# A change to a kernel

A Trainium2 kernel in raw Bass. Each change is traced through the code before it is run; then its result is given, and at the end why.

## The inputs

From the reference program:

~~~python
kernel_name = 'mk_gps_d1_gnn_r8_cc8d86'
~~~

The reference program's inputs, by name, type and shape:

~~~text
x: float32 [1250, 512]
src: int32 [41250]
dst: int32 [41250]
L0_gnn_lin_W: float32 [512, 512]
L0_gnn_lin_b: float32 [512]
L0_gnn_lin_a: float32 [512]
L0_gnn_conv_W1: float32 [2, 512, 512]
L0_gnn_conv_b1: float32 [2, 512]
L0_gnn_conv_a: float32 [2]
L0_gnn_conv_W2: float32 [2, 512, 512]
L0_gnn_conv_b2: float32 [2, 512]
L0_gnn_bn_gamma: float32 [2, 512]
L0_gnn_bn_beta: float32 [2, 512]
L0_mix_w_qkv: float32 [512, 1536]
L0_mix_w_out: float32 [512, 512]
L0_mix_b_out: float32 [512]
L0_mix_ln_scale: float32 [512]
L0_ffn_gfc1_w: float32 [512, 512]
L0_ffn_gfc1_b: float32 [512]
L0_ffn_gfc2_w: float32 [8, 512]
L0_ffn_gfc2_b: float32 [8]
L0_ffn_W1: float32 [256, 512]
L0_ffn_b1: float32 [256]
L0_ffn_W2: float32 [512, 256]
L0_ffn_b2: float32 [512]
L0_ffn_ln_g: float32 [512]
L0_ffn_ln_b: float32 [512]
L0_ffn_tv_W1: float32 [8, 256, 512]
L0_ffn_tv_b1: float32 [8, 256]
L0_ffn_tv_W2: float32 [8, 512, 256]
L0_ffn_tv_b2: float32 [8, 512]
L0_ffn_tv_ln_g: float32 [8, 512]
L0_ffn_tv_ln_b: float32 [8, 512]
~~~

## The kernel

This version passes the check below. Parts that the changes do not touch are left out, as marked.

~~~python
from contextlib import ExitStack
import concourse.bass as bass
from concourse import mybir
F32 = mybir.dt.float32
F16 = mybir.dt.float16
I32 = mybir.dt.int32
ALU = mybir.AluOpType
ACT = mybir.ActivationFunctionType
AX = mybir.AxisListType
N, D, H, F, E, L, EDGES = 1250, 512, 8, 256, 8, 2, 41250
DH = D // H
P = 125
T = N // P
P16 = P // 16 * 16
POOL_NORM = 2
KB = D // 128
FB = F // 128
CH = 2 * P
J = N // CH
COLS = EDGES // P
WIN = 50
NWIN = N // WIN
# ... lines 23 to 28 left out
WK = T * WIN
OH_S, OH_D = WC * 128, WC * SPAN
OHS = 2 * (OH_S + OH_D)
HT = T // 2
# ... lines 33 to 39 stand in the diff
COL = {}
for _name, _n in (("lin_b", 4), ("lin_a", 4), ("b1", 8), ("b2", 8), ("gamma", 8), ("beta", 8), ("conv_a", 2),
                  ("gfc1_b", 4), ("ffn_b1", 2), ("tv_b1", 16), ("gfc2_b", 8), ("gfc2_bc", 1)):
    COL[_name] = (sum(n for _, n in COL.values()), _n)
NCOL = sum(n for _, n in COL.values())
WEIGHTS = ["lin", "up0", "k", "q", "v", "out", "down0", "up1", "down1", "gate"]
SLOTS = 3
AT_ONCE = 5
PE_EXPERTS = 4
PE_SHARE = (4, 3, 4, 3)
# ... lines 50 to 55 stand in the diff
    QV += [("v", _t)] + ([("q", Q_FIRST + _t)] if Q_FIRST + _t < T else [])
# ... lines 57 to 71 stand in the diff
        if name == phase:
            return total
        if (who is None or by == who) and (hi or not high):
            total += uses
    raise KeyError(phase)
UNITS = [(0, 1), (2, 3), (4, 5), (6, 7), (8,), (9,)]
# ... lines 78 to 81 left out
def first_window(phase):
    at = 0
    for name, n in WINDOWS.items():
        if name == phase:
            return at
# ... lines 87 to 93 stand in the diff
    with ExitStack() as ctx:
        def sb(name, shape, dt=F32):
            return ctx.enter_context(nc.sbuf_tensor(name, shape, dt))
        def sem(name):
            return ctx.enter_context(nc.semaphore(name))
        ps = ctx.enter_context(nc.psum_tensor("ps", [128, 8, 512], F32))
        def bank(family, slot):
            if family == "t":
                return ps[:, slot, 0:CH]
            return ps[:, {"z": 0, "n": 0, "x": 4, "y": 6}[family] + slot, :]
        x = sb("x", [P, T, D])
        r1 = sb("r1", [128, T * D])
        r2 = sb("r2", [128, T * D])
        r3 = sb("r3", [128, T * D])
        late = sb("late", [128, 2 * T * D + N * T // 2])
        r4, r5 = late[:, 0:T * D], late[:, T * D:2 * T * D]
# ... lines 110 to 112 left out
        def nat16(r):
            return r[0:P].bitcast(F16).rearrange("p (h t c) -> p h t c", h=2, t=T)
        def tr32(r):
            return r[:, 0:KB * N].rearrange("p (k n) -> p k n", k=KB)
        def tr16(r, blocks=KB):
            return r[:, 0:blocks * N].bitcast(F16).rearrange("p (h k n) -> p h k n", h=2, k=blocks)
        xn_nat, xn_t = nat32(r5), tr16(r1)
        lin_t, in_t = tr32(r3), tr16(r4)
        u_nat = [nat16(r2), nat16(r3)]
        gnn_t = tr32(r2)
# ... lines 123 to 129 stand in the diff
        hid_t = tr16(r2, FB)
        centred = nat32(r1)
        squares = r4[0:P, 0:2 * D].rearrange("p (b c) -> p b c", b=2)
        tv = late[:, 0:2 * E * KB * F].rearrange("p (w e n) -> p w e n", w=2, e=E)
        stage = sb("stage", [128, KB * D])
        wm32 = stage[:, :].rearrange("p (w n) -> p w n", w=2)
        wslot = sb("wslot", [128, SLOTS, 2, KB, D], F16)
# ... lines 137 to 139 left out
        assert WEIGHTS.index("gate") % SLOTS == 0
        ohs = sb("ohs", [128, OHS], F16)
# ... lines 142 to 154 left out
        rows = sb("rows", [P, 2, D])
# ... lines 156 to 172 left out
        stat = sb("stat", [128, KB * J * 6])
# ... lines 174 to 210 left out
        got_x = [sem(f"got_x{i}") for i in range(HT)]
        got_tvrow, got_wm, got_tv, got_ln = sem("got_tvrow"), sem("got_wm"), sem("got_tv"), sem("got_ln")
        stored = sem("stored")
        full = {f: sem(f"{f}_full") for f in USES}
        high = {f: sem(f"{f}_high") for f in USES}
        free = {(f, e): sem(f"{f}_free_{e}") for f in USES for e in ("act", "dve")}
# ... lines 217 to 221 left out
        dve_step, pool_step = sems("dve_step", "pool_step")
# ... lines 223 to 228 left out
        var_ready, std_ready, norm_ready, ln_done = sems("var_ready", "std_ready", "norm_ready", "ln_done")
        v_high, k_max, k_exp, q_exp, q_rec, q_soft, mixed = sems("v_high", "k_max", "k_exp", "q_exp", "q_rec", "q_soft", "mixed")
# ... lines 231 to 238 left out
        def wait_full(eng, family, phase, i):
            eng.wait_ge(full[family], before(family, phase) + i + 1)
        def wait_high(eng, family, phase, i):
            eng.wait_ge(high[family], before(family, phase, high=True) + i + 1)
        def wait_done(eng, family, phase, n):
            who = entry(family, phase)[2]
            eng.wait_ge(free[family, who], RING[family] + before(family, phase, who) + n)
        def wait_bank(pe, family, phase, i, slot):
            names = [u[0] for u in USES[family]]
            _, _, who, _ = entry(family, phase)
            pe.wait_ge(free[family, who], before(family, phase, who) + i + 1)
            if names.index(phase):
                last, uses, by, _ = USES[family][names.index(phase) - 1]
                if by != who:
                    pe.wait_ge(free[family, by], before(family, last, by) + uses + slot + 1)
            if phase in BANKS_FROM:
                source, last, uses = BANKS_FROM[phase]
                if slot < min(RING[family], RING[source]):
                    wait_done(pe, source, last, uses + slot)
# ... lines 258 to 311 left out
        def _(pe):
# ... lines 313 to 319 left out
            def window(phase, i):
# ... lines 321 to 323 left out
                _, at = nc.values_load_multi_w_load_instructions(
# ... lines 325 to 333 left out
            def passes(out, stat_, mov, blocks, start=True, stop=True, ready=None):
                n = 0
                for b in range(blocks):
                    if ready:
                        ready(b)
                    for hs, hm in ((0, 0), (0, 1), (1, 0)):
                        last = nc.tensor.matmul(out, stat_(hs, b), mov(hm, b), start=start and n == 0,
                                                stop=stop and n == 3 * blocks - 1)
                        n += 1
                return last
            def product(phase, i, slot, w, m, mov, chunk):
                wait_bank(pe, "t", phase, i, slot)
                passes(bank("t", slot), lambda h, b: w[:, h, b, m * 128:(m + 1) * 128],
                       lambda h, b: mov[:, h, b, chunk], KB).then_inc(full["t"], 1)
# ... lines 348 to 355 left out
            def natural_tile(family, phase, mov, w, t, use):
                slot = use % RING[family]
                wait_bank(pe, family, phase, use, slot)
                passes(bank(family, slot)[0:P, :], lambda h, b: mov[:, h, b, t * P:(t + 1) * P], lambda h, b: w[:, h, b, :], KB
                       ).then_inc(full[family], 1)
            def natural(phase, mov, w, blocks=KB, ready=None, bias=None):
                with pe.Fori(0, HT) as i:
                    if ready:
                        ready(i)
                    for c in range(2):
# ... lines 366 to 368 left out
                        passes(bank("n", c)[0:P, :], lambda h, b: mov[:, h, b, bass.ts(2 * i + c, P)],
                               lambda h, b: w[:, h, b, :], blocks, start=not bias).then_inc(full["n"], 1)
            def up_tile(layer, t):
# ... lines 372 to 375 left out
                passes(bank("x", t % 2)[0:P, :], lambda h, b: in_t[:, h, b, t * P:(t + 1) * P],
                       lambda h, b: weight(f"up{layer}")[:, h, b, :], KB, ready=ready).then_inc(full["x"], 1)
            def flip_tile_to_t(family, phase, src, t):
# ... lines 379 to 382 left out
                mm_.then_inc(full[family], 1)
            def flip_tile_to_nat(family, phase, src, t, ready=None):
# ... lines 385 to 390 left out
                mm_.then_inc(full[family], 1)
# ... lines 392 to 397 left out
            for j in range(J):
                wait_done(pe, "x", "xn", 2 * j + 2)
# ... lines 400 to 404 left out
            wait_weight(pe, "up0")
# ... lines 406 to 432 left out
            wait_done(pe, "z", "qv", 2 * T)
            wait_done(pe, "x", "kn", T)
            for b in range(2):
                wait_bank(pe, "z", "ctx", b, 2 + b)
                for q in range(2):
                    part = slice((2 * b + q) * 128, (2 * b + q + 1) * 128)
# ... lines 439 to 444 stand in the diff
            flip_q(0)
            flip_q(1)
            wait_weight(pe, "out")
            for p in range(KB):
                wait_done(pe, "z", "ctx", p // 2 + 1)
                wait_bank(pe, "n", "m", p, p % 2)
                passes(bank("n", p % 2), lambda h, b: ctx16[:, h, p, :], lambda h, b: weight("out")[:, h, p, :], 1
                       ).then_inc(full["n"], 1)
                if p == 1:
                    window("ctx", 0)
# ... lines 455 to 470 stand in the diff
                for h in tiles:
                    for p in range(2):
                        last = nc.tensor.matmul(bank("t", m), u_nat[layer][:, p, h, m * 128:(m + 1) * 128], counts(h)[:, chunk],
                                                start=(start and h == 0 and p == 0), stop=(stop and h == tiles[-1] and p == 1))
                return last
            def gather(layer, general):
                def chunk_sums(j, chunk, tiles):
                    for m in range(KB):
# ... lines 479 to 483 left out
                        last.then_inc(full["t"], 1)
                if layer:
                    chunk_sums(0, slice(0, CH), [T - 1])
                with pe.Fori(layer, J) as j:
                    chunk_sums(j, bass.ts(j, CH), range(T))
            def layers(general):
                for layer in range(L):
                    if layer == 0:
# ... lines 492 to 497 stand in the diff
                                up_tile(1, t)
                            if t >= 2:
                                wait_done(pe, "x", "up1", t - 1)
                                for m in range(KB if t < T + 1 else 0):
                                    if t == 2:
                                        wait_bank(pe, "t", "agg1", m, m)
                                    add_tiles(1, m, [t - 2], lambda h: adj[:, h], slice(0, CH), start=True)
# ... lines 505 to 526 left out
            for r in range(2):
                wait_bank(pe, "x", "rows", r, r)
                nc.tensor.matmul(bank("x", r)[0:P, :], ones[0:E, 0:P], tvrow[:, r, :], start=True, stop=True
                                 ).then_inc(full["x"], 1)
            wait_weight(pe, "gate")
            for g in range(HT + 2):
                for t in (2 * g, 2 * g + 1):
                    if g < HT:
                        flip_tile_to_nat("y", "gnn", gnn_t, t, lambda m: pe.wait_ge(layer_out, KB * g + m + 1))
# ... lines 536 to 539 left out
                if g >= 2:
                    wait_done(pe, "x", "x2", 2 * g - 2)
# ... lines 542 to 544 left out
            nc.tensor.matmul(bank("x", 0)[:, 0:E], ones[:, :], g_part[:, :], start=True, stop=True).then_inc(full["x"], 1)
            wait_bank(pe, "x", "g", 1, 1)
            nc.tensor.matmul(bank("x", 1)[0:E, 0:P], g_part[:, :], ones[:, 0:P], start=True, stop=True).then_inc(full["x"], 1)
# ... lines 548 to 559 left out
            wait_done(pe, "y", "gnn", T)
# ... lines 561 to 573 left out
            natural("ffn2", hid_t, w2m, blocks=FB, ready=lambda i: pe.wait_ge(tmp_free, KB + 2 * KB * J + J + i + 1),
# ... lines 575 to 579 left out
        def _(act):
            nc.scalar.preload_act_table(ACT.Sqrt)
            def scale_weight(name):
                i = WEIGHTS.index(name)
                act.wait_ge(got_w, 16 * (i + 1))
                nc.scalar.activation(stage[:, :], stage[:, :], ACT.Copy, scale=S_W).then_inc(w_scaled, 1)
# ... lines 586 to 602 left out
            def deviations(lo, hi, turn, rows_=P, scaled=0):
                act.wait_ge(var_ready, turn + 1)
                nc.scalar.activation(std[0:rows_, lo:hi], mv[0:rows_, lo:hi, 1], ACT.Sqrt,
                                     bias=eps[0:rows_, scaled:scaled + 1], scale=S_X ** -2 if scaled == 1 else 1.0
                                     ).then_inc(std_ready, 1)
            def high_tile_nat(family, phase, dst, scale, t, slot):
                wait_full(act, family, phase, t)
                nc.scalar.activation(dst[:, 0, t, :], bank(family, slot)[0:P, :], ACT.Copy, scale=scale
                                     ).then_inc(high[family], 1)
# ... lines 612 to 620 stand in the diff
                act.wait_ge(got_w, 16)
                nc.scalar.activation(quarter(wslot[:, 0, 0].rearrange("p k n -> p (k n)"), m), quarter(stage[:, :], m), ACT.Copy,
                                     scale=S_W).then_inc(lin_high, 1)
            def lin_blocks(j, blocks):
                chunk = slice(j * CH, (j + 1) * CH)
                for m in blocks:
# ... lines 627 to 629 left out
                    nc.scalar.activation(lin_neg[:, m, :], bank("t", m), ACT.Relu, bias=lin_minus[:, m:m + 1], scale=-1 / S_W)
                    nc.scalar.activation(lin_t[:, m, chunk], bank("t", m), ACT.Relu, bias=lin_bias[:, m:m + 1], scale=1 / S_W
                                         ).then_inc(free["t", "act"], 1)
            def high_in(j, blocks):
                chunk = slice(j * CH, (j + 1) * CH)
                for m in blocks:
                    act.wait_ge(lin_out, KB * j + m + 1)
                    nc.scalar.activation(in_t[:, 0, m, chunk], lin_t[:, m, chunk], ACT.Copy).then_inc(in_high, 1)
            def normalize_pair(g):
                act.wait_ge(norm_ready, TURN["xn"] + g + 1)
# ... lines 640 to 645 left out
                high_tile_t("xn", xn_t, t)
# ... lines 647 to 659 left out
                        high_tile_t("xn", xn_t, t)
# ... lines 661 to 685 left out
            for i, (kind, t) in enumerate(QV):
                if kind == "q":
# ... lines 688 to 690 left out
                    wait_done(act, "z", "qv", i + 1)
                    nc.scalar.activation(q_nat[:, t, :], q_nat[:, t, :], ACT.Exp, scale=S_XW).then_inc(q_exp, 1)
# ... lines 693 to 696 left out
                else:
                    wait_full(act, "z", "qv", i)
                    nc.scalar.activation(v_nat[:, 0, t, :], bank("z", i % 4)[0:P, :], ACT.Copy, scale=1 / S_W).then_inc(v_high, 1)
# ... lines 700 to 705 left out
            for b in range(2):
                wait_full(act, "z", "ctx", b)
                for hh in range(2):
                    part = slice(hh * DH, hh * DH + DH)
                    last = nc.scalar.activation(ctx16[part, 0, 2 * b:2 * b + 2, part],
# ... lines 711 to 729 stand in the diff
                    high_weight("up1")
                if t in (4, 5):
                    (scale_weight if t == 4 else high_weight)("down1")
            act.wait_ge(rare_ready, 1)
# ... lines 734 to 741 left out
            def product_out(layer, j, m):
                wait_full(act, "t", f"agg{layer}", KB * j + m)
                act.wait_ge(tmp_free, KB * (J * layer + j) + m + 1)
                nc.scalar.activation(act_tmp[:, m, :], bank("t", m), ACT.Identity, bias=bias_a[:, KB * layer + m:KB * layer + m + 1],
                                     scale=S_H / S_X).then_inc(free["t", "act"], 1)
            def top(layer, j, m):
                act.wait_ge(prelu_out, KB * (J * layer + j) + m + 1)
                nc.scalar.activation(a_t[:, 0, m, j * CH:(j + 1) * CH], act_tmp[:, m, :], ACT.Copy).then_inc(hid_high, 1)
# ... lines 750 to 755 left out
            def hidden(i):
                m, j = divmod(i, J)
                wait_full(act, "t", "ffn1", i)
                act.wait_ge(tmp_free, 2 * KB * J + i + 1)
                for out in (hid_t[:, 0, m, j * CH:(j + 1) * CH], act_tmp[:, i % KB, :]):
                    last = nc.scalar.activation(out, bank("t", i % KB), ACT.Relu, bias=b1m[:, m:m + 1], scale=1 / S_W)
                last.then_inc(free["t", "act"], 1)
            def relu_chunk(layer, chunk, lo=0, hi=KB):
                for m in range(lo, hi):
                    nc.scalar.activation(gnn_t[:, m, chunk], gnn_t[:, m, chunk], ACT.Relu, bias=bn_shift[:, m:m + 1],
                                         scale=bn_scale[:, m:m + 1]).then_inc(layer_out, 1)
            def high_in1(j, lo=0, hi=KB):
                chunk = slice(j * CH, (j + 1) * CH)
                for m in range(lo, hi):
                    nc.scalar.activation(in_t[:, 0, m, chunk], gnn_t[:, m, chunk], ACT.Relu, bias=bn_shift[:, m:m + 1],
                                         scale=bn_scale[:, m:m + 1]).then_inc(in_high, 1)
            for layer in range(L):
# ... lines 773 to 779 stand in the diff
                            normalize(mix_nat, mix_nat, t)
                def down_out(j, m):
                    wait_full(act, "t", f"down{layer}", KB * j + m)
                    nc.scalar.activation(gnn_t[:, m, j * CH:(j + 1) * CH], bank("t", m), ACT.Identity,
                                         bias=col("b2", KB * layer + m), scale=1 / (S_W * S_H)).then_inc(free["t", "act"], 1)
# ... lines 785 to 798 stand in the diff
                down_out(J - 1, KB - 1)
                act.wait_ge(norm_ready, turn + 1)
                if layer:
                    relu_chunk(layer, slice(0, CH), 0, KB - 1)
                else:
                    high_in1(0, 0, KB - 1)
                deviations(KB - 1, KB, turn + 1, rows_=128)
                act.wait_ge(norm_ready, turn + 2)
                if layer:
# ... lines 808 to 818 stand in the diff
                for m in range(KB):
                    wait_full(act, "t", "gate", KB * j + m)
                    nc.scalar.activation(bank("t", m), bank("t", m), ACT.Relu, bias=col("gfc1_b", m), scale=S_XW,
                                         accum_out=gsum[:, m, j:j + 1]).then_inc(free["t", "act"], 1)
            for g in range(HT + 2):
                if g + 1 < HT:
                    relu_chunk(L - 1, slice((g + 1) * CH, (g + 2) * CH))
                if g < HT:
                    deviations(2 * g, 2 * g + 2, TURN["x2"] + g, scaled=1)
                if 1 <= g <= HT:
                    for t in (2 * g - 2, 2 * g - 1):
                        high_tile_t("x2", x2_t, t)
                if g < HT:
                    act.wait_ge(norm_ready, TURN["x2"] + g + 1)
# ... lines 833 to 837 left out
            for k in range(PE_EXPERTS):
                e = E - PE_EXPERTS + k
                nc.scalar.activation(g_diag[:, k, :], ident[:, :], ACT.Copy, scale=gcol[:, e:e + 1]).then_inc(diag_ready, 1)
            def high_w1(part):
                act.wait_ge(merged, merged_at(part))
                columns = slice(part * 128, (part + 1) * 128)
                nc.scalar.activation(w1m[:, 0, :, columns], wm32[:, 0, :].rearrange("p (k f) -> p k f", k=KB)[:, :, columns],
                                     ACT.Copy, scale=S_W).then_inc(wm_high, 1)
            def high_w2(h):
                act.wait_ge(merged, merged_at(FB + h))
                part = slice(h * D, (h + 1) * D)
                nc.scalar.activation(wm16[:, 1, 0, part], wm32[:, 1, part], ACT.Copy, scale=S_W).then_inc(wm_high, 1)
# ... lines 850 to 857 left out
            def scale_unit(u):
                for t in UNITS[u]:
                    if pool_adds(t):
                        act.wait_ge(centre_done, t + 1)
                        act.wait_ge(norm_ready, TURN["out"] + u + 1)
                        nc.scalar.activation(centred[:, t, :], centred[:, t, :], ACT.Copy, scale=rstd[0:P, t:t + 1]
                                             ).then_inc(ln_done, 1)
            for u, tiles in enumerate(UNITS):
# ... lines 866 to 871 left out
                part = slice(tiles[0], tiles[-1] + 1)
                nc.scalar.activation(std[0:P, part], row_square[:, part], ACT.Sqrt, bias=eps[0:P, 2:3], scale=1 / D
                                     ).then_inc(std_ready, 1)
# ... lines 875 to 877 left out
        def _(dve):
            steps = [0]
            def then(ins):
                ins.then_inc(dve_step, 1)
                steps[0] += 1
                dve.wait_ge(dve_step, steps[0])
            column = []
            def first_columns(w):
                _, at = nc.values_load_multi_w_load_instructions(
# ... lines 887 to 889 left out
            def window(phase, i):
                w = first_window(phase) + i
                slot, at = w % 2, column[w]
# ... lines 893 to 915 left out
            def low_tile_nat(family, phase, dst, scale, t, slot):
                wait_high(dve, family, phase, t)
                low(dst[:, 1, t, :], bank(family, slot)[0:P, :], dst[:, 0, t, :], scale).then_inc(free[family, "dve"], 1)
            def aggregate(lo, hi):
                for t_ in range(lo, hi):
                    last = nc.vector.bn_aggr(mv[0:P, t_, :], stat[0:P, 6 * t_:6 * t_ + 6])
                last.then_inc(var_ready, 1)
            def normalizer(lo, hi, turn):
                dve.wait_ge(std_ready, turn + 1)
                then(nc.vector.reciprocal(rstd[0:P, lo:hi], std[0:P, lo:hi]))
                nc.vector.scalar_tensor_tensor(shift[0:P, lo:hi], mv[0:P, lo:hi, 0], -1.0, rstd[0:P, lo:hi], ALU.mult,
                                               ALU.mult).then_inc(norm_ready, 1)
            def pair_statistics(src, g):
                for t in (2 * g, 2 * g + 1):
# ... lines 930 to 938 stand in the diff
                dve.wait_ge(w_high, 1)
                return low(quarter(wslot[:, 1, 1].rearrange("p k n -> p (k n)"), m), quarter(stage[:, :], m),
                           quarter(wslot[:, 1, 0].rearrange("p k n -> p (k n)"), m), S_W)
            def deviation_of(g):
                dve.wait_ge(got_x[g], 32)
                pair_statistics(x, g)
            def reciprocal_of(g):
                if g < POOL_NORM:
                    normalizer(2 * g, 2 * g + 2, TURN["xn"] + g)
                else:
                    dve.wait_ge(std_ready, TURN["xn"] + g + 1)
                    nc.vector.reciprocal(rstd[0:P, 2 * g:2 * g + 2], std[0:P, 2 * g:2 * g + 2]).then_inc(norm_ready, 1)
# ... lines 951 to 956 left out
                    low_tile_t("xn", xn_t, t)
# ... lines 958 to 962 left out
            def lin_chunk(j):
                chunk = slice(j * CH, (j + 1) * CH)
                for m in range(KB):
                    wait_done(dve, "t", "lin", KB * j + m + 1)
                    nc.vector.scalar_tensor_tensor(lin_t[:, m, chunk], lin_neg[:, m, :], lin_minus[:, KB + m:KB + m + 1],
                                                   lin_t[:, m, chunk], ALU.mult, ALU.add).then_inc(lin_out, 1)
# ... lines 969 to 984 left out
            nc.vector.tensor_scalar(lin_bias[:, :], col("lin_b", 0, KB), S_X, None, ALU.mult).then_inc(lin_neg_ready, 1)
# ... lines 986 to 1011 left out
            nc.vector.tensor_scalar(first[:, 1:2], first[:, 1:2], -1.0, 0.0, ALU.add, ALU.max).then_inc(firsts, 1)
            nc.vector.tensor_scalar(tile_i, ints[:, 0, :], 1 / P, -0.496, ALU.mult, ALU.add).then_inc(dve_step, 1)
# ... lines 1014 to 1017 left out
            nc.vector.scalar_tensor_tensor(src_tile, src_tile, float(P), tile_i, ALU.is_ge, ALU.add).then_inc(dve_step, 1)
# ... lines 1019 to 1038 left out
            for j in range(J):
                for m in range(KB):
# ... lines 1041 to 1044 left out
                    nc.vector.tensor_scalar(k_t[:, m, j * CH:(j + 1) * CH], bank("t", m), S_XW, None, ALU.mult, ALU.max,
                                            accum_out=kmax[:, m, j:j + 1]).then_inc(free["t", "dve"], 1)
# ... lines 1047 to 1052 left out
            def q_shift(i, t):
                wait_full(dve, "z", "qv", i)
                q = heads_of(bank("z", i % 4)[0:P, :])
                then(nc.vector.tensor_reduce(qmax[:, t, :], q, AX.X, ALU.max))
                nc.vector.tensor_tensor(heads_of(q_nat[:, t, :]), q, per_head(qmax[:, t, :]), ALU.subtract).then_inc(free["z", "dve"], 1)
# ... lines 1058 to 1061 left out
            for i, (kind, t) in enumerate(QV):
# ... lines 1063 to 1069 left out
                else:
                    window("v", t)
                    dve.wait_ge(v_high, t + 1)
                    low(v_nat[:, 1, t, :], bank("z", i % 4)[0:P, :], v_nat[:, 0, t, :], 1 / S_W).then_inc(free["z", "dve"], 1)
# ... lines 1074 to 1079 left out
            for b in range(2):
                wait_high(dve, "z", "ctx", b)
                for hh in range(2):
                    part = slice(hh * DH, hh * DH + DH)
                    last = low(ctx16[part, 1, 2 * b:2 * b + 2, part],
# ... lines 1085 to 1092 stand in the diff
            def add_self(lo, hi):
                for h in range(lo, hi):
# ... lines 1095 to 1126 stand in the diff
                nc.vector.memset(general[:, 2, :], 0.0).then_inc(g_low, 1)
                nc.vector.memset(rel[:, 0], 0.0).then_inc(g_oh, 1)
                with dve.Fori(0, NWIN) as w:
                    with dve.Fori(0, COLS // 2) as c:
                        dve.wait_ge(g_used, w * (COLS // 2) + c + 1)
                        for b in range(2):
                            e = 2 * c + b
                            nc.vector.tensor_scalar(general[:, b, P:], iota_mem[:, 0:WK], win_key[:, bass.ds(w, 1)],
                                                    keys[:, bass.ds(e, 1)], ALU.add, ALU.is_equal)
# ... lines 1136 to 1140 left out
                    part = bass.ts(w, WIN)
# ... lines 1142 to 1151 left out
            def prelu_pair(layer, j, m):
                at = KB * (J * layer + j)
# ... lines 1154 to 1157 left out
                for q in (m, m + 1):
                    dve.wait_ge(neg_ready, at + q + 1)
                    nc.vector.scalar_tensor_tensor(act_tmp[:, q, :], act_tmp[:, q, :], 0.0, negative[:, q, :], ALU.max, ALU.add
                                                   ).then_inc(prelu_out, 1)
            def low_in1(j):
                chunk = slice(j * CH, (j + 1) * CH)
                shifted = (negative, act_tmp)[j % 2]
                for m in range(KB):
                    if j > 1:
                        dve.wait_ge(in_low, KB * (J + j - 2) + m + 1)
                    nc.vector.tensor_scalar(shifted[:, m, :], gnn_t[:, m, chunk], bn_scale[:, m:m + 1], bn_shift[:, m:m + 1],
                                            ALU.mult, ALU.add).then_inc(bn_out, 1)
                for m in range(KB):
                    dve.wait_ge(bn_out, KB * j + m + 1)
                    dve.wait_ge(in_high, KB * (J + j) + m + 1)
                    nc.vector.scalar_tensor_tensor(in_t[:, 1, m, chunk], shifted[:, m, :], 0.0, in_t[:, 0, m, chunk],
                                                   ALU.max, ALU.subtract).then_inc(in_low, 1)
            for layer in range(L):
                for j in range(J):
# ... lines 1177 to 1189 stand in the diff
                        wait_done(dve, "t", f"down{layer}", KB * j + m + 1)
                        ins = nc.vector.bn_stats(bn_stat[:, m, bass.ts(j, 6)], gnn_t[:, m, bass.ts(j, CH)])
                    ins.then_inc(dve_step, 1)
                steps[0] += J - 1
                for part, (lo, hi) in enumerate(BN_PARTS):
                    for m in range(lo, hi):
                        wait_done(dve, "t", f"down{layer}", KB * (J - 1) + m + 1)
                        ins = nc.vector.bn_stats(bn_stat[:, m, 6 * (J - 1):], gnn_t[:, m, (J - 1) * CH:])
                    then(ins)
# ... lines 1199 to 1205 stand in the diff
                    then(nc.vector.tensor_tensor(shift_, mv[:, lo:hi, 0], scale, ALU.mult))
# ... lines 1207 to 1216 stand in the diff
                        low_up(1, t)
            dve.wait_ge(got_ln, 32)
            then(nc.vector.tensor_scalar(rows[:, 0:2, :], rows[:, 0:2, :], 1 - LN_MERGE * E, None, ALU.mult))
            for r in range(2):
                wait_full(dve, "x", "rows", r)
                nc.vector.scalar_tensor_tensor(rows[:, r, :], bank("x", r)[0:P, :], LN_MERGE, rows[:, r, :], ALU.mult, ALU.add
                                               ).then_inc(free["x", "dve"], 1)
            dve.wait_ge(mixed, T)
            for g in range(HT + 1):
                if g < HT:
                    for t in (2 * g, 2 * g + 1):
                        wait_full(dve, "y", "gnn", t)
                        nc.vector.tensor_tensor(x[:, t, :], bank("y", t % 2)[0:P, :], x[:, t, :], ALU.add
                                                ).then_inc(free["y", "dve"], 1)
                    wait_done(dve, "y", "gnn", 2 * g + 2)
# ... lines 1232 to 1234 left out
                        low_tile_t("x2", x2_t, t)
# ... lines 1236 to 1241 left out
            nc.vector.tensor_reduce(g_part[:, :], g_terms[:, :, :], AX.X, ALU.add).then_inc(g_ready, 1)
            wait_full(dve, "x", "g", 0)
            nc.vector.tensor_tensor(gcol[:, :], bank("x", 0)[:, 0:E], col("gfc2_b", 0, E), ALU.add).then_inc(g_col, 1)
# ... lines 1245 to 1248 left out
            def merge(total, task, experts):
                halves = [(total[:, k:k + n], lambda e, k=k, n=n: task(e)[:, k:k + n])
                          for n in [total.shape[1] // 2] for k in (0, n)]
                for e in range(experts):
                    for h, (out, part) in enumerate(halves):
                        if e:
                            dve.wait_ge(merged, half_done[0] + 2 * e + h - 1)
                        nc.vector.scalar_tensor_tensor(out, part(e), gcol[:, e:e + 1], out, ALU.mult, ALU.add).then_inc(merged, 1)
                half_done[0] += 2 * experts
                dve.wait_ge(merged, half_done[0])
            def add_pe_part(total, bank_, n):
                dve.wait_ge(pe_merged, n)
                nc.vector.tensor_tensor(total, bank_, total, ALU.add).then_inc(merged, 1)
# ... lines 1262 to 1265 left out
            def low_w1(part):
                dve.wait_ge(wm_high, part + 1)
                low(w1m[:, 1, :, part * 128:(part + 1) * 128], w1_part(wm32[:, 0, :], part),
                    w1m[:, 0, :, part * 128:(part + 1) * 128], S_W).then_inc(wm_split, 1)
            merge(w1_part(wm32[:, 0, :], 0), lambda e: w1_part(tv[:, 0, e, :], 0), E - PE_SHARE[0])
            wait_full(dve, "x", "g", 1)
            nc.vector.tensor_scalar(grow[:, :], bank("x", 1)[0:E, 0:P], cols[0:E, COL["gfc2_bc"][0]:COL["gfc2_bc"][0] + 1], None,
                                    ALU.add).then_inc(g_vec, 1)
# ... lines 1274 to 1280 left out
            nc.vector.tensor_scalar(b1m[:, :], b1m[:, :], S_X, None, ALU.mult).then_inc(b1_done, 1)
# ... lines 1282 to 1301 left out
            def residual(u):
                for t in UNITS[u]:
                    wait_full(dve, "n", "ffn2", t)
                    nc.vector.scalar_tensor_tensor(x2_nat[:, t, :], bank("n", t % 2)[0:P, :], S_XW * S_X, x2_nat[:, t, :],
                                                   ALU.mult, ALU.add, accum_out=row_sum[:, t:t + 1]).then_inc(free["n", "dve"], 1)
                wait_done(dve, "n", "ffn2", UNITS[u][-1] + 1)
                part = slice(UNITS[u][0], UNITS[u][-1] + 1)
                nc.vector.tensor_scalar(row_minus[:, part], row_sum[:, part], -1 / D, None, ALU.mult).then_inc(minus_ready, 1)
            def centre(u):
                dve.wait_ge(minus_ready, u + 1)
                for t in UNITS[u]:
                    nc.vector.scalar_tensor_tensor(centred[:, t, :], x2_nat[:, t, :], row_minus[:, t:t + 1], rows[:, 0, :],
                                                   ALU.add, ALU.mult).then_inc(centre_done, 1)
            def finish_unit(u):
                dve.wait_ge(std_ready, TURN["out"] + u + 1)
                part = slice(UNITS[u][0], UNITS[u][-1] + 1)
                nc.vector.reciprocal(rstd[0:P, part], std[0:P, part]).then_inc(norm_ready, 1)
                dve.wait_ge(norm_ready, TURN["out"] + u + 1)
                dve.wait_ge(centre_done, UNITS[u][-1] + 1)
                for t in UNITS[u]:
                    if not pool_adds(t):
                        nc.vector.scalar_tensor_tensor(x2_nat[:, t, :], centred[:, t, :], rstd[0:P, t:t + 1], x[:, t, :],
                                                       ALU.mult, ALU.add).then_inc(out_dve, 1)
# ... lines 1325 to 1332 left out
        def _(pool):
            steps = [0]
            def then(ins):
                ins.then_inc(pool_step, 1)
                steps[0] += 1
                pool.wait_ge(pool_step, steps[0])
# ... lines 1339 to 1352 left out
            def normalize(g):
                pool.wait_ge(norm_ready, TURN["xn"] + g + 1)
                for t in (2 * g, 2 * g + 1):
                    nc.gpsimd.tensor_scalar(xn_nat[:, t, :], x[:, t, :], mv[0:P, t, 0:1], rstd[0:P, t:t + 1], ALU.subtract, ALU.mult
                                            ).then_inc(ln_done, 1)
# ... lines 1358 to 1388 left out
            def mix_tile(t):
                pool.wait_ge(ln_done, T + t + 1)
                then(nc.gpsimd.tensor_tensor(mix_nat[:, t, :], mix_nat[:, t, :], rows[:, 1, :], ALU.mult))
                nc.gpsimd.tensor_tensor(x[:, t, :], x[:, t, :], mix_nat[:, t, :], ALU.add).then_inc(mixed, 1)
# ... lines 1393 to 1433 left out
def kernel(**inputs):
# ... lines 1435 to 1447 left out
    src, dst = (arr(n).reshape(COLS, P) for n in ("src", "dst"))
# ... lines 1449 to 1479 left out
~~~

## The check

Each version is built for the chip and then run in the instruction-level simulator with its race detector on. The run must end, and the outputs must be finite and agree with the reference within bounds. A version can fail by a data race, a semaphore race, a deadlock, NaN or inf, wrong values, a read of memory that it has not written, or a refusal by the build. The simulator fills memory that was never written with NaN and refuses most reads of bytes that still belong to an earlier tile. The race detector takes semaphore waits and drains, with what follows from them, as order. Queue order serves between TensorE's matmuls and transposes, except in the row-tile case below; on another engine it does not order a compute instruction's write after an earlier compute instruction's read, whatever the distance. It also counts as data races, when nothing orders them, two engines on one PSUM bank and 32-partition quadrant, reads included; two matmuls from different row tiles of one tiling mode into one bank and quadrant; and two Pool instructions in which different Q7 cores both read or both write the same 16 partitions, the cores being counted from each operand's start partition. A wait on an engine's compute instruction covers its earlier compute instructions. Most reads of SBUF or PSUM bytes last written under another tensor's name are refused, padding included.

## Change 1, to the kernel above

~~~diff
--- before.py
+++ after.py
@@ -33,7 +33,7 @@
 LN_EPS, BN_EPS, LN_MERGE = 1e-5, 1e-5, 0.03
 F16_EXACT = 2048.0
 LO_TILES = 8
-TURN = {"xn": 0, "mix": HT, "bn": HT + 1, "x2": HT + 1 + 2 * L, "out": 2 * HT + 1 + 2 * L}
+TURN = {"xn": 0, "mix": HT, "bn0": HT + 1, "mixd": HT + 3, "bn1": HT + 4, "x2": HT + 6, "out": 2 * HT + 6}
 BN_PARTS = ((0, KB - 1), (KB - 1, KB))
 S_X, S_W, S_H, S_K, S_Q, S_M = 16.0, 256.0, 1 / 16, 256.0, 1024.0, 256.0
 S_XW = 1 / (S_X * S_W)
@@ -50,6 +50,7 @@
 S_B, LOW_ROW = 64.0, 32
 WINDOWS = {"up0": 4, "k": 6, "v": 10, "ctx": 1, "mix": 4}
 UP_LAG, FIRSTS_AT, K_EVERY = 6, 2, 3
+MIXED_NOW = T - 2
 Q_FIRST, KN_LAG = 7, 2
 QV = [("q", _t) for _t in range(Q_FIRST)]
 for _t in range(T):
@@ -57,15 +58,15 @@
 assert len(QV) == 2 * T and 2 * (Q_FIRST - KN_LAG) == T
 USES = {
     "z": [("qv", 2 * T, "dve", 0), ("ctx", 2, "dve", 1)],
-    "n": [("m", KB, "dve", 1), ("mix", T, "dve", 0), ("ffn2", T, "dve", 0)],
+    "n": [("m", KB, "dve", 1), ("mix", MIXED_NOW, "dve", 0), ("ffn2", T, "dve", 0)],
     "t": [("lin", 20, "act", 0), ("k", 20, "dve", 0), ("agg0", 20, "act", 0), ("down0", 20, "act", 0),
           ("agg1", 20, "act", 0), ("down1", 20, "act", 0), ("gate", 20, "act", 0), ("ffn1", 10, "act", 0)],
     "x": [("xn", T, "dve", 1), ("up0", T, "dve", 1), ("kn", T, "dve", 1), ("qt", T, "dve", 1),
           ("up1", T, "dve", 1), ("rows", 2, "dve", 0), ("x2", T, "dve", 1), ("g", 2, "dve", 0)],
-    "y": [("gnn", T, "dve", 0)],
+    "y": [("mixd", T - MIXED_NOW, "dve", 0), ("gnn", T, "dve", 0)],
 }
 RING = {"z": 4, "n": 2, "t": 4, "x": 2, "y": 2}
-BANKS_FROM = {"qv": ("t", "k", 17), "m": ("z", "qv", 17), "agg0": ("n", "mix", 9), "ffn2": ("t", "ffn1", 9)}
+BANKS_FROM = {"qv": ("t", "k", 17), "m": ("z", "qv", 17), "agg0": ("n", "mix", MIXED_NOW - 1), "ffn2": ("t", "ffn1", 9)}
 def before(family, phase, who=None, high=False):
     total = 0
     for name, uses, by, hi in USES[family]:
@@ -87,7 +88,7 @@
         at += n
     raise KeyError(phase)
 assert sum(WINDOWS.values()) == NWIN and J == HT
-assert WINDOWS["up0"] == T - UP_LAG and WINDOWS["k"] == (KB * J - 1) // K_EVERY and WINDOWS["v"] == T and WINDOWS["mix"] < T - 3
+assert WINDOWS["up0"] == T - UP_LAG and WINDOWS["k"] == (KB * J - 1) // K_EVERY and WINDOWS["v"] == T and WINDOWS["mix"] < MIXED_NOW - 2
 READER = {"lin": ("t", "lin"), "up0": ("x", "up0"), "k": ("t", "k"), "q": ("z", "qv", QV.index(("q", T - 1)) + 1), "v": ("z", "qv"), "out": ("n", "m"),
           "down0": ("t", "down0"), "up1": ("x", "up1"), "down1": ("t", "down1"), "gate": ("t", "gate")}
 def gps_block(nc, dram):
@@ -123,7 +124,8 @@
         k_t, k_nat = tr32(r4), nat16(r5)
         q_nat, q_t = nat32(r3), tr16(r1)
         v_nat = nat16(r4)
-        mm = r5[:, 0:KB * D].bitcast(F16).rearrange("p (h k n) -> p h k n", h=2, k=KB)
+        mm = in_t[:, :, :, CH:CH + D]
+        qd_t = in_t[:, :, :, N - 2 * P:N]
         mix_nat = nat32(r3)
         a_t = tr16(r5)
         x2_nat, x2_t = nat32(r3), tr16(r1)
@@ -439,6 +441,11 @@
                     last = passes(bank("z", 2 + b)[:, q * 128:(q + 1) * 128], lambda h, t: v_nat[:, h, t, part],
                                   lambda h, t: k_nat[:, h, t, part], T)
                 last.then_inc(full["z"], 1)
+            def mix_tile(family, phase, t, use):
+                rows_ = (lambda h, b: q_t[:, h, b, t * P:(t + 1) * P]) if t < MIXED_NOW else (
+                    lambda h, b: qd_t[:, h, b, (t - MIXED_NOW) * P:(t - MIXED_NOW + 1) * P])
+                wait_bank(pe, family, phase, use, use % 2)
+                passes(bank(family, use % 2)[0:P, :], rows_, lambda h, b: mm[:, h, b, :], KB).then_inc(full[family], 1)
             def flip_q(t):
                 pe.wait_ge(q_soft, t + 1)
                 flip_tile_to_t("x", "qt", q_nat, t)
@@ -455,16 +462,17 @@
             flip_q(2)
             flip_q(3)
             wait_done(pe, "n", "m", KB)
-            for t in range(T):
+            for t in range(MIXED_NOW):
                 if t + 4 < T:
                     flip_q(t + 4)
                 wait_done(pe, "x", "qt", t + 1)
-                natural_tile("n", "mix", q_t, mm, t, t)
+                mix_tile("n", "mix", t, t)
                 if t < WINDOWS["mix"]:
                     window("mix", t)
-                if t == T - 3:
+                if t == MIXED_NOW - 2:
                     pe.wait_ge(chk_ready, 1)
                     nc.tensor.matmul(ps[0:1, 6, 0:2], ones[0:P, 0:1], chk[:, 0:2], start=True, stop=True).then_inc(chk_sum, 1)
+            wait_done(pe, "x", "qt", T)
             def low_count(h):
                 return lo_a[:, h] if h < LO_TILES else lo_b[:, h - LO_TILES]
             def add_tiles(layer, m, tiles, counts, chunk, start=False, stop=False):
@@ -492,6 +500,8 @@
                         wait_done(pe, "x", "up0", T)
                         pe.wait_ge(adj_ready if general else self_ready, 1)
                     else:
+                        for t in range(MIXED_NOW, T):
+                            mix_tile("y", "mixd", t, t - MIXED_NOW)
                         wait_weight(pe, "up1")
                         for t in range(T + 2):
                             if t < T:
@@ -612,9 +622,15 @@
             def normalize(dst, src, t):
                 nc.scalar.activation(dst[:, t, :], src[:, t, :], ACT.Identity, bias=shift[0:P, t:t + 1],
                                      scale=rstd[0:P, t:t + 1]).then_inc(ln_done, 1)
-            def high_tile_t(phase, dst, t, scale=1.0):
+            def high_q(t):
+                if t < MIXED_NOW:
+                    high_tile_t("qt", q_t, t, S_Q)
+                else:
+                    high_tile_t("qt", qd_t, t, S_Q, t - MIXED_NOW)
+            def high_tile_t(phase, dst, t, scale=1.0, column=None):
+                at = t if column is None else column
                 wait_full(act, "x", phase, t)
-                nc.scalar.activation(dst[:, 0, :, t * P:(t + 1) * P],
+                nc.scalar.activation(dst[:, 0, :, at * P:(at + 1) * P],
                                      bank("x", t % 2)[:, 0:KB * P].rearrange("p (k n) -> p k n", k=KB), ACT.Copy,
                                      scale=scale).then_inc(high["x"], 1)
             def high_lin(m):
@@ -711,19 +727,19 @@
                                                 bank("z", 2 + b)[part, 0:256].rearrange("p (q d) -> p q d", q=2)[:, :, part],
                                                 ACT.Copy, scale=1 / (S_X * S_K))
                 last.then_inc(high["z"], 1)
-            high_tile_t("qt", q_t, 0, S_Q)
-            high_tile_t("qt", q_t, 1, S_Q)
+            high_q(0)
+            high_q(1)
             act.wait_ge(k_max, 2)
             for p in range(KB):
                 wait_full(act, "n", "m", p)
                 nc.scalar.activation(mm[:, 0, p, :], bank("n", p % 2), ACT.Identity, scale=krec[:, p:p + 1]).then_inc(high["n"], 1)
                 if p == 1:
                     window("ctx", 0)
-            high_tile_t("qt", q_t, 2, S_Q)
-            high_tile_t("qt", q_t, 3, S_Q)
-            for t in range(T):
+            high_q(2)
+            high_q(3)
+            for t in range(MIXED_NOW):
                 if t + 4 < T:
-                    high_tile_t("qt", q_t, t + 4, S_Q)
+                    high_q(t + 4)
                 if t < WINDOWS["mix"]:
                     window("mix", t)
                 if t == 0:
@@ -773,7 +789,7 @@
                 for j in range(J):
                     prelu_chunk(layer, j)
                     if layer == 0 and j == 2:
-                        deviations(0, T, TURN["mix"])
+                        deviations(0, MIXED_NOW, TURN["mix"])
                     if layer == 0 and j > 2:
                         act.wait_ge(norm_ready, TURN["mix"] + 1)
                         for t in (2 * j - 6, 2 * j - 5):
@@ -785,14 +801,14 @@
                 for j in range(J - 1):
                     for m in range(KB):
                         down_out(j, m)
-                    if layer == 0 and j < 3:
+                    if layer == 0 and j < 2:
                         for t in (2 * j + 4, 2 * j + 5):
                             normalize(mix_nat, mix_nat, t)
                     if layer and j == 0:
                         scale_weight("gate")
                     if layer and j == 1:
                         high_weight("gate")
-                turn = TURN["bn"] + 2 * layer
+                turn = TURN[f"bn{layer}"]
                 for m in range(KB - 1):
                     down_out(J - 1, m)
                 deviations(0, KB - 1, turn, rows_=128)
@@ -808,11 +824,18 @@
                     relu_chunk(layer, slice(0, CH), KB - 1, KB)
                 else:
                     high_in1(0, KB - 1, KB)
-                    act.wait_ge(mixed, T)
+                    act.wait_ge(mixed, MIXED_NOW)
+                    wait_full(act, "y", "mixd", T - MIXED_NOW - 1)
                     for j in range(1, J):
+                        if j == 2:
+                            deviations(MIXED_NOW, T, TURN["mixd"])
+                            act.wait_ge(norm_ready, TURN["mixd"] + 1)
+                            for t in range(MIXED_NOW, T):
+                                normalize(mix_nat, mix_nat, t)
                         for c in range(2):
                             high_in1(j, 2 * c, 2 * c + 2)
                             high_tile_nat("x", "up1", u_nat[1], 1 / S_W, 2 * j - 2 + c, c)
+                    act.wait_ge(mixed, T)
                     for t in (T - 2, T - 1):
                         high_tile_nat("x", "up1", u_nat[1], 1 / S_W, t, t % 2)
             def gate_chunk(j):
@@ -930,9 +953,15 @@
                     last = nc.vector.bn_stats(stat[0:P, 6 * t:6 * t + 6], src[:, t, :])
                 then(last)
                 aggregate(2 * g, 2 * g + 2)
-            def low_tile_t(phase, dst, t, scale=1.0):
+            def low_q(t):
+                if t < MIXED_NOW:
+                    low_tile_t("qt", q_t, t, S_Q)
+                else:
+                    low_tile_t("qt", qd_t, t, S_Q, t - MIXED_NOW)
+            def low_tile_t(phase, dst, t, scale=1.0, column=None):
+                at = t if column is None else column
                 wait_high(dve, "x", phase, t)
-                tile = slice(t * P, (t + 1) * P)
+                tile = slice(at * P, (at + 1) * P)
                 low(dst[:, 1, :, tile], bank("x", t % 2)[:, 0:KB * P].rearrange("p (k n) -> p k n", k=KB), dst[:, 0, :, tile],
                     scale).then_inc(free["x", "dve"], 1)
             def low_up0(m):
@@ -1085,8 +1114,8 @@
                                bank("z", 2 + b)[part, 0:256].rearrange("p (q d) -> p q d", q=2)[:, :, part],
                                ctx16[part, 0, 2 * b:2 * b + 2, part], 1 / (S_X * S_K))
                 last.then_inc(free["z", "dve"], 1)
-            low_tile_t("qt", q_t, 0, S_Q)
-            low_tile_t("qt", q_t, 1, S_Q)
+            low_q(0)
+            low_q(1)
             for p in range(KB):
                 wait_high(dve, "n", "m", p)
                 low(mm[:, 1, p, :], bank("n", p % 2), mm[:, 0, p, :], krec[:, p:p + 1]).then_inc(free["n", "dve"], 1)
@@ -1095,32 +1124,33 @@
                     diagonal = adj[:, h, h * P:(h + 1) * P]
                     last = nc.vector.tensor_tensor(diagonal, diagonal, ident[0:P, 0:P], ALU.add)
                 return last
-            low_tile_t("qt", q_t, 2, S_Q)
-            low_tile_t("qt", q_t, 3, S_Q)
+            low_q(2)
+            low_q(3)
             dve.wait_ge(got_rows, 32)
-            for t in range(T):
+            def mix_out(family, phase, t, use):
+                wait_full(dve, family, phase, use)
+                nc.vector.scalar_tensor_tensor(mix_nat[:, t, :], bank(family, use % 2)[0:P, :],
+                                               1 / (S_Q * S_M * DH ** 0.5 * N), rows[:, 0, :], ALU.mult, ALU.add
+                                               ).then_inc(free[family, "dve"], 1)
+            for t in range(MIXED_NOW):
                 if t < WINDOWS["mix"]:
                     window("mix", t)
                 if t + 4 < T:
-                    low_tile_t("qt", q_t, t + 4, S_Q)
-                wait_full(dve, "n", "mix", t)
-                nc.vector.scalar_tensor_tensor(mix_nat[:, t, :], bank("n", t % 2)[0:P, :],
-                                               1 / (S_Q * S_M * DH ** 0.5 * N), rows[:, 0, :], ALU.mult, ALU.add
-                                               ).then_inc(free["n", "dve"], 1)
-                if t == T - 4:
+                    low_q(t + 4)
+                mix_out("n", "mix", t, t)
+                if t == MIXED_NOW - 3:
                     dve.wait_ge(adj_freed, 2 + NWIN)
                     nc.vector.tensor_reduce(chk[:, 0:1], adj_sum[:, :], AX.X, ALU.add)
                     nc.vector.tensor_scalar(stat[0:P, 64:64 + NWIN], adj_sum[:, :], F16_EXACT, None, ALU.is_ge, ALU.add,
                                             accum_out=chk[:, 1:2]).then_inc(chk_ready, 1)
-                if t == T - 3:
                     add_self(0, T).then_inc(self_ready, 1)
-                if t == T - 2:
+                if t == MIXED_NOW - 2:
                     dve.wait_ge(chk_sum, 1)
                     then(nc.vector.tensor_copy(chk[0:1, 2:4], ps[0:1, 6, 0:2]))
                     then(nc.vector.scalar_tensor_tensor(chk[0:1, 2:3], chk[0:1, 2:3], float(EDGES), chk[0:1, 3:4], ALU.not_equal,
                                                         ALU.add))
                     nc.vector.tensor_scalar(rare[:, 0:1], chk[0:1, 2:3], 0.0, None, ALU.is_gt).then_inc(rare_ready, 1)
-            wait_done(dve, "n", "mix", T)
+            wait_done(dve, "n", "mix", MIXED_NOW)
             dve.wait_ge(rare_ready, 1)
             is_rare = dve.value_load(rare[0:1, 0:1], min_val=0, max_val=1)
             with dve.If(is_rare):
@@ -1177,13 +1207,13 @@
                     for m in range(0, KB, 2):
                         prelu_pair(layer, j, m)
                         if layer == 0 and j < 2:
-                            for t in ((0, 1), (2, 3, 4), (5, 6), (7, 8, 9))[2 * j + m // 2]:
+                            for t in range(4 * j + m, 4 * j + m + 2):
                                 last = nc.vector.bn_stats(stat[0:P, 6 * t:6 * t + 6], mix_nat[:, t, :])
                     if layer == 0 and j == 1:
                         then(last)
-                        aggregate(0, T)
+                        aggregate(0, MIXED_NOW)
                     if layer == 0 and j == 2:
-                        normalizer(0, T, TURN["mix"])
+                        normalizer(0, MIXED_NOW, TURN["mix"])
                 bn_stat = stat[:, :].rearrange("p (m j s) -> p m (j s)", m=KB, j=J)
                 with dve.Fori(0, J - 1) as j:
                     for m in range(KB):
@@ -1199,7 +1229,7 @@
                     for m in range(lo, hi):
                         last = nc.vector.bn_aggr(mv[:, m, :], bn_stat[:, m, :])
                     last.then_inc(var_ready, 1)
-                    dve.wait_ge(std_ready, TURN["bn"] + 2 * layer + part + 1)
+                    dve.wait_ge(std_ready, TURN[f"bn{layer}"] + part + 1)
                     scale, shift_ = bn_scale[:, lo:hi], bn_shift[:, lo:hi]
                     then(nc.vector.reciprocal(scale, std[:, lo:hi]))
                     then(nc.vector.tensor_tensor(scale, scale, col("gamma", KB * layer + lo, hi - lo), ALU.mult))
@@ -1207,10 +1237,20 @@
                     nc.vector.tensor_tensor(shift_, col("beta", KB * layer + lo, hi - lo), shift_, ALU.subtract
                                             ).then_inc(norm_ready, 1)
                 if layer == 0:
-                    dve.wait_ge(norm_ready, TURN["bn"] + 2)
+                    dve.wait_ge(norm_ready, TURN["bn0"] + 2)
                     low_in1(0)
+                    for t in range(MIXED_NOW, T):
+                        mix_out("y", "mixd", t, t - MIXED_NOW)
                     for j in range(1, J):
+                        if j == 2:
+                            normalizer(MIXED_NOW, T, TURN["mixd"])
                         low_in1(j)
+                        if j == 1:
+                            wait_done(dve, "y", "mixd", T - MIXED_NOW)
+                            for t in range(MIXED_NOW, T):
+                                last = nc.vector.bn_stats(stat[0:P, 6 * t:6 * t + 6], mix_nat[:, t, :])
+                            then(last)
+                            aggregate(MIXED_NOW, T)
                         for t in (2 * j - 2, 2 * j - 1):
                             low_up(1, t)
                     for t in (T - 2, T - 1):
~~~

### Trace

1. The diff, hunk by hunk.
   - `TURN`: bn0=6, mixd=8, bn1=9, x2=11, out=16 (T=10, HT=5).
   - `MIXED_NOW`=8. `USES`: "mix" in family n drops to 8 uses, and family y (banks 6, 7) gains "mixd" with 2. `BANKS_FROM["agg0"]` becomes 7, and one assert changes.
   - `mm` moves from r5 to `in_t` (r4) columns 250:762. New `qd_t` is `in_t` columns 1000:1250.
   - PE: new `mix_tile`, mix loop over 8 tiles, chk matmul (bank 6) at t=6, and mixd at the start of layer 1.
   - ACT: `high_q`, deviations(0,8), normalize pairs moved, `mixed` wait cut to 8, mixd deviations and normalize at j=2, and `mixed` T waited on after the loop.
   - DVE: `low_q`, `mix_out`, chk at t=5 and 6, bn_stats in pairs, and mixd work between `low_in1` calls.

2. Turn counts. `aggregate`, `deviations` and `normalizer` each increment once per turn. The order is xn 0..4, mix 5, bn0 6 and 7, mixd 8, bn1 9 and 10, x2 11..15, out 16 onwards. On DVE the mixd aggregate comes after both bn0 parts and before layer 1. On ACT the mixd deviations come after both bn0 deviations. The counts match.

3. Does `mm` in r4 overwrite live bytes? r4 holds `v_nat`, which the ctx matmuls read. ACT writes `mm[:, 0, p, :]` after `wait_full(act, "n", "m", p)`. PE issues the m matmuls after ctx, and waits `wait_done(pe, "z", "ctx", p // 2 + 1)` first. The ctx reads are therefore finished. `qd_t` tiles 8 and 9 are written after their qt flips, which are later still on PE. All views lie in `late`, so the tensor name is unchanged.

4. Is `mm` or `qd_t` overwritten before mixd reads it? `high_in1(0)` and `low_in1(0)` write columns 0:250, which meet neither 250:762 nor 1000:1250. Before j=1, ACT has `wait_full(act, "y", "mixd", T - MIXED_NOW - 1)`, and DVE has run both `mix_out` calls, each with a `wait_full`. So the matmuls have finished reading. That question closes on those waits.

5. Banks. In agg0, slot 0 waits for mix use 7 (t=6, bank 0) and slot 1 for use 8 (t=7, bank 1), the true last uses. Family y: gnn use 0 needs `free["y","dve"]` at 0+2+0+1=3; the seed is RING=2, so one mixd release suffices. Bank 6 held chk. DVE reads it at t=6, before it frees mix t=7; PE waits for that release through agg0 slot 1, long before mixd. No collision appears.

6. Could the chk handshake deadlock? DVE raises `chk_ready` at t=5 after `mix_out` 5. PE waits for it at t=6 after issuing tile 6, whose bank was freed by tile 4. DVE at t=6 first consumes tile 6 and then waits for `chk_sum`. The `mix` windows end at t=3 and `adj_freed` precedes `add_self`. The handshake advances.

7. Statistics. j=0 covers tiles 0,1 and 2,3; j=1 covers 4,5 and 6,7. ACT normalizes 0,1 at j=3, 2,3 at j=4, then 4,5 and 6,7 in the down loop: eight tiles. mixd uses columns 48:60 of `stat` and entries 8 and 9 of `mv`, `std`, `rstd` and `shift`. The bn0 bn_aggr reads of `stat` end before, through `var_ready` and the `std_ready` wait. The bn1 rewrite follows the mixd `std_ready` wait. Sound.

8. What shares r3? `mix_nat = nat32(r3)` gives tile t the fp32 range 512t to 512t+512 per partition. Tile 8 is 4096:4608, tile 9 is 4608:5120. `u_nat` for layer 1 is `nat16(r3)`, 10240 f16 with h outermost. Its high tile t is at fp32 256t to 256t+256, its low tile t at 2560+256t.
   - High tiles 0..7 cover 0:2048, mix tiles 0..3.
   - Low tiles 0..5 cover 2560:4096, mix tiles 5..7.
   - Low tile 6 covers 4096:4352, low tile 7 covers 4352:4608. Together they are exactly mix tile 8.
   - Low tiles 8 and 9 are mix tile 9.

9. Is mix tile 8 finished before low tiles 6 and 7 are written? The old ACT code waited `act.wait_ge(mixed, T)` ahead of the loop, so every up1 high, and every low behind `wait_high`, followed all of Pool's mixing. The new wait ahead of the loop is `act.wait_ge(mixed, MIXED_NOW)`, that is 8. The value T is waited for after the loop.
   - j=1: ACT emits highs 0 and 1, DVE lows 0 and 1. These touch mix tiles 0 and 5, covered by 8.
   - j=2: ACT normalizes mix tiles 8 and 9, raising `ln_done`, then emits highs 2 and 3.
   - j=4: ACT emits highs 6 and 7, still before `act.wait_ge(mixed, T)`. DVE then runs `low_up(1, t)` for t=6 and 7, writing low tiles 6 and 7 over 4096:4608.

10. What does Pool do with that range? `mix_tile(8)` waits for `ln_done` T+9, then multiplies `mix_nat[:, 8, :]` in place and adds it to `x`, raising `mixed` to 9. It starts only after ACT's normalize at j=2. No printed DVE wait on `mixed` precedes the lows: `dve.wait_ge(mixed, T)` stands after the `rows` work, beyond the whole loop. The PE path (up_tile, x banks) shows no wait on Pool's mixing either.

11. Could another chain order it? DVE's j=2..4 work depends on ACT's `in_high` and x highs, none of which follows `mixed` 9. ACT's normalize precedes DVE's low, but that says nothing about Pool. The body of `low_up` is left out; at j=4 the printed loop calls it right after `low_in1`, and the diff adds no wait there for that j. The Trainium skill's overview states that engines run in parallel and synchronize only through semaphores, so likely finishing times give no order. Pool's read and write of mix tile 8 and DVE's write of low tiles 6 and 7 are left unordered.

12. Tiles 8 and 9 are safe: their highs follow `act.wait_ge(mixed, T)`, and so do their lows. The later `rows` rewrite follows those lows too. The defect is confined to mix tile 8.

13. Weighing: the counts, banks and the r4 move hold. The relaxed `mixed` wait leaves two engines on r3 fp32 columns 4096:4608 with no order, which the race detector should report whatever the timing. Wrong values would only be a consequence. The forecast is a data race; the only remaining doubt is the unprinted `low_up` body.

Verdict before the run: it fails with a data race (chance of passing: 6 in 100).

### Result

The version failed with a data race.

~~~text
RaceCondition: Single-core race (core 0)
WRITE(r3) without proper synchronization with prior op READ(r3) which is Pool instruction #121, but this WRITE is only synchronized with Pool instructions through #119.
Prior Instruction I-11074 :  PL TensorTensor wait:S[pool_step]>=10 out=[dt.float32@x_set+4096:[[5120, 125], [1, 512]]] in=[dt.float32@x_set+4096:[[5120, 125], [1, 512]], dt.float32@r3_set+4096:[[5120, 125], [1, 512]]] op=AluOpType.add  update:S[mixed]++1
Current Instruction I-10396 : DVE TensorScalarPtr wait:S[x_high]>=47 out=[dt.float16@r3_set+8192:[[10240, 125], [1, 512]]] in=[dt.float32@ps_set+2048:[[4096, 125], [1, 512]], 0.00390625, dt.float16@r3_set+3072:[[10240, 125], [1, 512]]] op0=AluOpType.mult reverse0=False op1=AluOpType.subtract reverse1=False apply_transpose=False is_tensor_scalar_addr=False is_scalar_tensor_tensor=True is_tensor_tensor_scan=False negate_second_output=False  update:S[x_free_dve]++1
~~~

## Trying a fix

Steps 8 to 10 found it. Pool #121 reads `r3` columns 4096 to 4607, mix tile 8; DVE's low up1 tile 6 begins at fp16 8192, the same bytes, and reaches only #119. ACT must wait for Pool before raising highs 6 and 7, at `j == J - 1`; `wait_high` then carries that order to DVE.

~~~diff
--- before.py
+++ after.py
@@ -828,4 +828,6 @@
                     wait_full(act, "y", "mixd", T - MIXED_NOW - 1)
                     for j in range(1, J):
+                        if j == J - 1:
+                            act.wait_ge(mixed, T)
                         if j == 2:
                             deviations(MIXED_NOW, T, TURN["mixd"])
@@ -836,5 +838,4 @@
                             high_in1(j, 2 * c, 2 * c + 2)
                             high_tile_nat("x", "up1", u_nat[1], 1 / S_W, 2 * j - 2 + c, c)
-                    act.wait_ge(mixed, T)
                     for t in (T - 2, T - 1):
                         high_tile_nat("x", "up1", u_nat[1], 1 / S_W, t, t % 2)
~~~

Highs 6 to 9 now follow all ten increments of `mixed`, so lows 6 to 9 do too. Lows up to tile 5 end at column 4096 and touch only mix tiles 0 to 7, covered by the wait for 8. Pool's last tiles need `ln_done`, raised at j=2, so no cycle should arise. Waiting for the final count leaves no later increment uncounted. A fault in left-out lines, hidden by the first stop, is the remaining risk. Chance of passing: 88 in 100.

The patched version passed the check.

The pass confirms, in the simulator only and not on a chip, that the moved wait closes the race and that no later fault shows. The patch cures it. It orders slightly more than tile 8 needs: `high_in1(4)` and highs 6 and 7 now also wait for Pool's tile 9. A count of T - 1 likely covers low tiles 6 and 7 if the wait for T after the loop stays. A DVE wait before `low_up(1, 6)` is another place. Neither of these two was run.

## Why change 1 failed

The rule that decides the case stands in the check: semaphore waits and drains, with what follows from them, count as order between two engines, and likely finishing times do not. The Trainium skill's architecture overview calls unsynchronized concurrent access to the same memory a real hazard. Before the change, ACT's wait for T ahead of the loop protected these bytes. On a chip a late Pool would add overwritten bytes into `x`; whether Pool is ever that late was not run.

The trace in hindsight. The forecast was right, and steps 8 to 10 decided it: they name the bytes, the iteration and the count that is too low.

Step 11 rested on the left-out body of `low_up`, and step 9 on lows running behind `wait_high`. The message's `wait:S[x_high]>=47` confirms the latter for tile 6, and its "only synchronized with Pool instructions through #119" settles that no unseen wait orders it. The patched version keeps the new banks, turns and r4 layout, and its pass supports steps 2 to 7 in the simulator.

To carry over. When a wait that guarded a whole loop is split into a smaller count before it and the full count after it, map each iteration's writes, both halves of a split-precision buffer, onto the aliased buffer's tiles and check which count covers each.
